# Attention: the causal mask on diagonal score tiles moves from mask matmuls before the exponential to a GpSimd select on the probabilities after it

A Trainium2 kernel in raw Bass, reviewed for correctness before it was run.

## The reference

~~~python
import numpy as np
import jax
import jax.numpy as jnp
def _softmax(x, axis=-1):
    return jax.nn.softmax(x, axis=axis)
def _gelu(x):
    return jax.nn.gelu(x, approximate=True)
def _silu(x):
    return jax.nn.silu(x)
def _sigmoid(x):
    return jax.nn.sigmoid(x)
def _layernorm(x, axis=-1, eps=1e-05):
    m = jnp.mean(x, axis=axis, keepdims=True)
    v = jnp.var(x, axis=axis, keepdims=True)
    return (x - m) / jnp.sqrt(v + eps)
def _scatter_add(tgt, idx, src, axis=0):
    return tgt.at[idx].add(src)
def _segment_sum(src, seg, n):
    return jax.ops.segment_sum(src, seg, n)
kernel_name = 'mk_macaron_d2_jaxref_r8_b5838c'
def setup_inputs(seed: int=0):
    np.random.seed(seed)
    _w = jnp.asarray
    def _L0_attn_setup():
        import jax, jax.numpy as jnp
        import numpy as np
        import math
        N_EMBD = 256
        N_HEADS = 16
        HEAD_DIM = N_EMBD // N_HEADS
        CTX = 256
        def alibi_bias(seq_len: int, n_heads: int) -> jnp.ndarray:
            i = jnp.arange(seq_len)[:, None]
            j = jnp.arange(seq_len)[None, :]
            pos = jnp.where(j <= i, (j - i).astype(jnp.float32), 0.0)
            slopes = 2.0 ** (-8.0 / jnp.arange(1, n_heads + 1, dtype=jnp.float32))
            return slopes[:, None, None] * pos[None, :, :]
        def causal_mask(seq_len: int) -> jnp.ndarray:
            i = jnp.arange(seq_len)[:, None]
            j = jnp.arange(seq_len)[None, :]
            return jnp.where(j > i, -jnp.inf, 0.0).astype(jnp.float32)
        key = jax.random.key(seed)
        k_x, k_qkv, k_o = jax.random.split(key, 3)
        scale = 1.0 / math.sqrt(N_EMBD)
        x = jax.random.normal(k_x, (2, CTX, N_EMBD), dtype=jnp.float32)
        W_qkv = jax.random.normal(k_qkv, (N_EMBD, 3 * N_EMBD), dtype=jnp.float32) * scale
        W_o = jax.random.normal(k_o, (N_EMBD, N_EMBD), dtype=jnp.float32) * scale
        return {'x': x, 'W_qkv': W_qkv, 'W_o': W_o}
    _L0_attn_in = _L0_attn_setup()
    def _L0_ffn_setup():
        import jax, jax.numpy as jnp
        import numpy as np
        GROUP_SIZE = 64
        def ternary_quant(w_fp32, g=GROUP_SIZE):
            w = w_fp32.astype(jnp.bfloat16)
            w_g = w.reshape(-1, g)
            scale = jnp.clip(jnp.mean(jnp.abs(w_g), axis=-1, keepdims=True), 1e-08, None)
            q = jnp.clip(jnp.round(w_g / scale), -1, 1)
            w_hat = (q * scale).reshape(w.shape)
            return w + jax.lax.stop_gradient(w_hat - w)
        def rms_norm(x):
            eps = jnp.finfo(x.dtype).eps.astype(jnp.float32)
            xf = x.astype(jnp.float32)
            inv = jax.lax.rsqrt(jnp.mean(xf * xf, axis=-1, keepdims=True) + eps)
            return (xf * inv).astype(x.dtype)
        key = jax.random.key(seed)
        k1, k2, k3 = jax.random.split(key, 3)
        B, S, D = (2, 256, 256)
        H = 4 * D
        x = jax.random.normal(k1, (B, S, D), dtype=jnp.float32).astype(jnp.bfloat16)
        w_gate_up = jax.random.normal(k2, (2 * H, D), dtype=jnp.float32) * 0.02
        w_proj = jax.random.normal(k3, (D, H), dtype=jnp.float32) * 0.02
        return {'x': x, 'w_gate_up': w_gate_up, 'w_proj': w_proj}
    _L0_ffn_in = _L0_ffn_setup()
    def _L1_attn_setup():
        import jax, jax.numpy as jnp
        import numpy as np
        B, S, E = (2, 256, 256)
        H = 16
        D = E // H
        def _rope(x):
            s, d = (x.shape[1], x.shape[3])
            pos = jnp.arange(s, dtype=jnp.float32)[:, None]
            theta = jnp.repeat(-jnp.arange(0, d, 2, dtype=jnp.float32) / d, 2)
            theta = jnp.power(10000.0, theta)
            angles = pos * theta[None, :]
            cos = jnp.cos(angles)[None, :, None, :]
            sin = jnp.sin(angles)[None, :, None, :]
            x_shift = jnp.stack((-x[..., 1::2], x[..., ::2]), axis=-1).reshape(x.shape)
            return x * cos + x_shift * sin
        key = jax.random.key(seed)
        ks = jax.random.split(key, 9)
        sc = 1.0 / np.sqrt(E)
        return {'x': jax.random.normal(ks[0], (B, S, E), jnp.float32), 'Wq': jax.random.normal(ks[1], (E, E), jnp.float32) * sc, 'bq': jax.random.normal(ks[2], (E,), jnp.float32) * 0.01, 'Wk': jax.random.normal(ks[3], (E, E), jnp.float32) * sc, 'bk': jax.random.normal(ks[4], (E,), jnp.float32) * 0.01, 'Wv': jax.random.normal(ks[5], (E, E), jnp.float32) * sc, 'bv': jax.random.normal(ks[6], (E,), jnp.float32) * 0.01, 'Wo': jax.random.normal(ks[7], (E, E), jnp.float32) * sc, 'bo': jax.random.normal(ks[8], (E,), jnp.float32) * 0.01}
    _L1_attn_in = _L1_attn_setup()
    def _L1_ffn_setup():
        import jax, jax.numpy as jnp
        import numpy as np
        def _sparsify_2to4(h):
            B, S, I = h.shape
            g = h.reshape(B, S, I // 4, 4)
            a = jnp.abs(g)
            _, idx = jax.lax.top_k(a, 2)
            pos = jnp.arange(4)
            mask = (pos == idx[..., 0:1]) | (pos == idx[..., 1:2])
            return (g * mask.astype(g.dtype)).reshape(B, S, I)
        key = jax.random.key(seed)
        k1, k2, k3, k4 = jax.random.split(key, 4)
        B, S, H, I = (4, 256, 256, 1024)
        x = jax.random.normal(k1, (B, S, H), dtype=jnp.float32)
        w_gate = jax.random.normal(k2, (H, I), dtype=jnp.float32) / np.sqrt(H)
        w_up = jax.random.normal(k3, (H, I), dtype=jnp.float32) / np.sqrt(H)
        w_down = jax.random.normal(k4, (I, H), dtype=jnp.float32) / np.sqrt(I)
        return {'x': x, 'w_gate': w_gate, 'w_up': w_up, 'w_down': w_down}
    _L1_ffn_in = _L1_ffn_setup()
    _d = {'L0_attn_x': _L0_attn_in['x'], 'L0_attn_W_qkv': _L0_attn_in['W_qkv'], 'L0_attn_W_o': _L0_attn_in['W_o'], 'L0_ffn_w_gate_up': _L0_ffn_in['w_gate_up'], 'L0_ffn_w_proj': _L0_ffn_in['w_proj'], 'L1_attn_Wq': _L1_attn_in['Wq'], 'L1_attn_bq': _L1_attn_in['bq'], 'L1_attn_Wk': _L1_attn_in['Wk'], 'L1_attn_bk': _L1_attn_in['bk'], 'L1_attn_Wv': _L1_attn_in['Wv'], 'L1_attn_bv': _L1_attn_in['bv'], 'L1_attn_Wo': _L1_attn_in['Wo'], 'L1_attn_bo': _L1_attn_in['bo'], 'L1_ffn_w_gate': _L1_ffn_in['w_gate'], 'L1_ffn_w_up': _L1_ffn_in['w_up'], 'L1_ffn_w_down': _L1_ffn_in['w_down']}
    _x0 = _d['L0_attn_x']
    _d['L0_attn_x'] = jax.random.normal(jax.random.fold_in(jax.random.key(seed), 1), (1, 2048, 256), dtype=_x0.dtype)
    del _x0
    return _d
def reference(L0_attn_x, L0_attn_W_qkv, L0_attn_W_o, L0_ffn_w_gate_up, L0_ffn_w_proj, L1_attn_Wq, L1_attn_bq, L1_attn_Wk, L1_attn_bk, L1_attn_Wv, L1_attn_bv, L1_attn_Wo, L1_attn_bo, L1_ffn_w_gate, L1_ffn_w_up, L1_ffn_w_down):
    def _L0_attn_ref(x, W_qkv, W_o):
        import jax, jax.numpy as jnp
        import numpy as np
        import math
        N_EMBD = 256
        N_HEADS = 16
        HEAD_DIM = N_EMBD // N_HEADS
        CTX = 256
        def alibi_bias(seq_len: int, n_heads: int) -> jnp.ndarray:
            i = jnp.arange(seq_len)[:, None]
            j = jnp.arange(seq_len)[None, :]
            pos = jnp.where(j <= i, (j - i).astype(jnp.float32), 0.0)
            slopes = 2.0 ** (-8.0 / jnp.arange(1, n_heads + 1, dtype=jnp.float32))
            return slopes[:, None, None] * pos[None, :, :]
        def causal_mask(seq_len: int) -> jnp.ndarray:
            i = jnp.arange(seq_len)[:, None]
            j = jnp.arange(seq_len)[None, :]
            return jnp.where(j > i, -jnp.inf, 0.0).astype(jnp.float32)
        bsz, seq_len, n_embd = x.shape
        qkv = jnp.einsum('bsd,de->bse', x, W_qkv)
        q, k, v = jnp.split(qkv, 3, axis=-1)
        def to_heads(t):
            return t.reshape(bsz, seq_len, N_HEADS, HEAD_DIM).transpose(0, 2, 1, 3)
        q, k, v = (to_heads(q), to_heads(k), to_heads(v))
        attn = jnp.einsum('bhqd,bhkd->bhqk', q, k) / math.sqrt(HEAD_DIM)
        attn = attn + alibi_bias(seq_len, N_HEADS)[None] + causal_mask(seq_len)[None, None]
        attn = jax.nn.softmax(attn, axis=-1)
        y = jnp.einsum('bhqk,bhkd->bhqd', attn, v)
        y = y.transpose(0, 2, 1, 3).reshape(bsz, seq_len, n_embd)
        return jnp.einsum('bsd,de->bse', y, W_o)
    def _L0_ffn_ref(x, w_gate_up, w_proj):
        import jax, jax.numpy as jnp
        import numpy as np
        GROUP_SIZE = 64
        def ternary_quant(w_fp32, g=GROUP_SIZE):
            w = w_fp32.astype(jnp.bfloat16)
            w_g = w.reshape(-1, g)
            scale = jnp.clip(jnp.mean(jnp.abs(w_g), axis=-1, keepdims=True), 1e-08, None)
            q = jnp.clip(jnp.round(w_g / scale), -1, 1)
            w_hat = (q * scale).reshape(w.shape)
            return w + jax.lax.stop_gradient(w_hat - w)
        def rms_norm(x):
            eps = jnp.finfo(x.dtype).eps.astype(jnp.float32)
            xf = x.astype(jnp.float32)
            inv = jax.lax.rsqrt(jnp.mean(xf * xf, axis=-1, keepdims=True) + eps)
            return (xf * inv).astype(x.dtype)
        wq_gu = ternary_quant(w_gate_up)
        gu = jnp.einsum('bsd,hd->bsh', x, wq_gu)
        gate, up = jnp.split(gu, 2, axis=-1)
        h = jax.nn.silu(gate) * up
        hn = rms_norm(h)
        wq_p = ternary_quant(w_proj)
        return jnp.einsum('bsh,dh->bsd', hn, wq_p)
    def _L1_attn_ref(x, Wq, bq, Wk, bk, Wv, bv, Wo, bo):
        import jax, jax.numpy as jnp
        import numpy as np
        B, S, E = (2, 256, 256)
        H = 16
        D = E // H
        def _rope(x):
            s, d = (x.shape[1], x.shape[3])
            pos = jnp.arange(s, dtype=jnp.float32)[:, None]
            theta = jnp.repeat(-jnp.arange(0, d, 2, dtype=jnp.float32) / d, 2)
            theta = jnp.power(10000.0, theta)
            angles = pos * theta[None, :]
            cos = jnp.cos(angles)[None, :, None, :]
            sin = jnp.sin(angles)[None, :, None, :]
            x_shift = jnp.stack((-x[..., 1::2], x[..., ::2]), axis=-1).reshape(x.shape)
            return x * cos + x_shift * sin
        b, s, e = x.shape
        xq = (jnp.einsum('bse,fe->bsf', x, Wq) + bq).reshape(b, s, H, D)
        xk = (jnp.einsum('bse,fe->bsf', x, Wk) + bk).reshape(b, s, H, D)
        xv = (jnp.einsum('bse,fe->bsf', x, Wv) + bv).reshape(b, s, H, D)
        xq = _rope(xq)
        xk = _rope(xk)
        scores = jnp.einsum('bqhd,bkhd->bhqk', xq, xk) / jnp.sqrt(jnp.float32(D))
        causal = jnp.triu(jnp.ones((s, s), bool), k=1)
        scores = jnp.where(causal[None, None], -jnp.inf, scores)
        attn = jax.nn.softmax(scores, axis=-1)
        out = jnp.einsum('bhqk,bkhd->bqhd', attn, xv).reshape(b, s, e)
        return jnp.einsum('bse,fe->bsf', out, Wo) + bo
    def _L1_ffn_ref(x, w_gate, w_up, w_down):
        import jax, jax.numpy as jnp
        import numpy as np
        def _sparsify_2to4(h):
            B, S, I = h.shape
            g = h.reshape(B, S, I // 4, 4)
            a = jnp.abs(g)
            _, idx = jax.lax.top_k(a, 2)
            pos = jnp.arange(4)
            mask = (pos == idx[..., 0:1]) | (pos == idx[..., 1:2])
            return (g * mask.astype(g.dtype)).reshape(B, S, I)
        h = jax.nn.silu(jnp.einsum('bsh,hi->bsi', x, w_gate)) * jnp.einsum('bsh,hi->bsi', x, w_up)
        h_sparse = _sparsify_2to4(h)
        return jnp.einsum('bsi,ih->bsh', h_sparse, w_down)
    x = L0_attn_x
    x = x + 0.5 * _L0_ffn_ref(_layernorm(x, axis=-1), L0_ffn_w_gate_up, L0_ffn_w_proj)
    x = x + _L0_attn_ref(_layernorm(x, axis=-1), L0_attn_W_qkv, L0_attn_W_o)
    x = x + 0.5 * _L0_ffn_ref(_layernorm(x, axis=-1), L0_ffn_w_gate_up, L0_ffn_w_proj)
    x = x + 0.5 * _L1_ffn_ref(_layernorm(x, axis=-1), L1_ffn_w_gate, L1_ffn_w_up, L1_ffn_w_down)
    x = x + _L1_attn_ref(_layernorm(x, axis=-1), L1_attn_Wq, L1_attn_bq, L1_attn_Wk, L1_attn_bk, L1_attn_Wv, L1_attn_bv, L1_attn_Wo, L1_attn_bo)
    x = x + 0.5 * _L1_ffn_ref(_layernorm(x, axis=-1), L1_ffn_w_gate, L1_ffn_w_up, L1_ffn_w_down)
    return x
_drawn_inputs = setup_inputs
def setup_inputs(seed=0):
    import zlib
    import numpy as np
    out = dict(_drawn_inputs(seed))
    spreads = {}
    factors = {'L1_attn_bq': 59.876, 'L1_attn_bk': 64.0, 'L1_attn_bv': 5.875, 'L1_attn_bo': 6.016}
    for name, (base, spread) in spreads.items():
        noise = np.random.default_rng([zlib.crc32(name.encode()), seed]).standard_normal(out[name].shape)
        drawn = base * np.exp(spread * noise) if base else spread * noise
        out[name] = jnp.asarray(drawn.astype(out[name].dtype))
    for name, factor in factors.items():
        out[name] = (out[name] * factor).astype(out[name].dtype)
    return out
~~~

## The kernel before

This version passed the check below.

Parts that the change does not touch are left out, as marked.

~~~python
from collections import namedtuple
from contextlib import ExitStack
import numpy as np
import concourse.bass as bass
from concourse import mybir
F32 = mybir.dt.float32
F32R = mybir.dt.float32r
BF16 = mybir.dt.bfloat16
ALU = mybir.AluOpType
ACT = mybir.ActivationFunctionType
AX = mybir.AxisListType
P = 128
TOK = 2048
D = 256
NT = TOK // P
BLK = 512
NB = TOK // BLK
TPB = BLK // P
KD = D // P
HEADS = 16
HD = D // HEADS
HID = 4 * D
NCH = HID // P
GCH = 4
GROUP = 64
HG = 4
NG = HEADS // HG
VW = 32
NPAIR = HEADS // 2
HALF = P // 2
Q_PARTS = (0, 0, 1)
K_PARTS = (0, 1, 0)
SECS = len(Q_PARTS)
XROW = 2 * HD
MROWS = 3
LN_EPS = 1e-5
RMS_EPS = float(np.finfo(np.float32).eps)
NEG = -3.0e38
def ds(a, n):
    return bass.ds(a, n)
def named(g, nc, prefix, names):
    sems = [nc.alloc_semaphore(name=f"{prefix}_{n}") for n in names.split()]
# ... lines 43 to 60 left out
LN_SEMS = "stat aggr var rstd xn tr xhi xlo"
# ... lines 62 to 99 left out
def setup_phase(nc, g, a):
    NW = KD * 2 * HID + NCH * D
    C = 512
    with ExitStack() as ctx:
        s = named(g, nc, "set", "cst xin w0 w1 w2 wb ab sums sc big neg mag wh df done misc")
        raw = ctx.enter_context(nc.sbuf_tensor("set_raw", [P, NW], F32))
        wb = ctx.enter_context(nc.sbuf_tensor("set_wb", [P, NW], BF16))
        ab = ctx.enter_context(nc.sbuf_tensor("set_abs", [P, NW], BF16))
        ones = ctx.enter_context(nc.sbuf_tensor("set_ones", [P, P], BF16))
        sc = ctx.enter_context(nc.sbuf_tensor("set_scale", [P, NW], BF16))
        SL = 4
        mag = ctx.enter_context(nc.sbuf_tensor("set_mag", [P, SL, C], BF16))
        what = ctx.enter_context(nc.sbuf_tensor("set_what", [P, SL, C], BF16))
# ... lines 113 to 115 left out
        def _(e):
# ... lines 117 to 121 left out
            e.dma_start(g.x[:, :, :], a["x"].rearrange("(t p) d -> p t d", p=P)).then_inc(s.xin, 16)
            e.dma_start(g.tri[:, :], a["tri"]).then_inc(s.xin, 16)
            for to, of in [("kx", "in_kx"), ("qx_alibi", "in_qx_alibi"), ("qx_rope", "in_qx_rope")]:
                e.dma_start(a[to], a[of]).then_inc(s.xin, 16)
            e.wait_ge(s.xin, 80)
        @block.gpsimd
        def _(e):
# ... lines 129 to 132 left out
            for c in range(n):
                cs = slice(c * C, (c + 1) * C)
                e.wait_ge(s.wh, c + 1)
                e.tensor_tensor(what[:, c % SL, :], what[:, c % SL, :], wb[:, cs], ALU.subtract).then_inc(s.df, 1)
# ... lines 137 to 149 left out
        def _(e):
            e.wait_ge(s.cst, 17)
            for c in range(n):
# ... lines 153 to 155 left out
                e.matmul(g.ps[:, c % 4, :], ones[:, :], ab[:, c * C:(c + 1) * C],
                         start=True, stop=True).then_inc(s.sums, 1)
        @block.vector
        def _(e):
# ... lines 160 to 162 left out
            for c in range(n):
                cs = slice(c * C, (c + 1) * C)
                h = c % SL
                e.wait_ge(s.sums, c + 1)
# ... lines 167 to 182 left out
def split_phase(nc, g, name, splits, loads=(), small=()):
    with ExitStack() as ctx:
        s = named(g, nc, name, "w hi lo sm")
        C = 1024
# ... lines 187 to 213 left out
def ffn_phase(nc, g, name, ternary, out=None, ahead=()):
# ... lines 215 to 217 left out
    with ExitStack() as ctx:
        s = named(g, nc, name, names)
        def sb(n, shape, dt):
            return ctx.enter_context(nc.sbuf_tensor(f"{name}_{n}", shape, dt))
# ... lines 222 to 235 left out
        else:
# ... lines 237 to 243 left out
            slots, TB = (0, 2, 4, 0, 2, 4, 0, 4), 2
        xp, hp = [g.xh, g.xl], [hh, hl]
        block = ctx.enter_context(nc.Block())
        @block.tensor
        def _(e):
            def gate_up(b, c):
# ... lines 250 to 253 left out
                elif not (is_first(b) and c < 3) and c != 1:
                    e.wait_ge(s.mul, n - 1 if c in (0, NCH - 1) else n - 2)
                for half in range(2):
                    col = half * HID + c * P
                    for k in range(KD):
                        if c == 0 and half == 0:
                            e.wait_ge(s.xlo, b * KD + k + 1)
                        for q, (w, x) in enumerate(terms):
                            ins = e.matmul(g.ps[:, slots[c] + half, :], w_up[w][:, k, col:col + P], xp[x][:, k, :],
                                           start=k == 0 and q == 0, stop=k == KD - 1 and q == len(terms) - 1)
                ins.then_inc(s.gu, 1)
            def down(b, u, tiles=range(TPB)):
# ... lines 266 to 268 left out
                for j in tiles:
                    todo = [(i, w, x) for i in range(GCH) for w, x in terms]
                    for q, (i, w, x) in enumerate(todo):
                        ins = e.matmul(g.ps[:, 6 + j // 2, (j % 2) * D:(j % 2 + 1) * D], hp[x][:, u, i, j * P:(j + 1) * P],
                                       w_dn[w][:, u * GCH + i, :], start=u == 0 and q == 0 and j % 2 == 0,
                                       stop=u == 1 and q == len(todo) - 1, skip_group_check=True)
                if j == TPB - 1:
                    ins.then_inc(s.dn if u else s.dnh, 1)
            def squares(b):
                e.wait_ge(s.sqc, b * NCH + NCH)
                for j in range(TPB):
                    for u in range(2):
                        ins = e.matmul(g.ps[:, 4, j:j + 1], ssq[:, u, j * P:(j + 1) * P], g.one_col[:, :],
                                       start=j == 0 and u == 0, stop=u == 1, skip_group_check=True)
                ins.then_inc(s.sqs, 1)
            def transposes(b):
# ... lines 285 to 365 left out
        def _(e):
# ... lines 367 to 377 left out
            PAIRS = [(0, 1), (0, 2), (0, 3), (1, 2), (1, 3), (2, 3)]
            def choose(b, u, i):
                un = b * 2 + u
                if i == 0:
                    e.wait_ge(s.abs, b * NCH + u * GCH + GCH)
# ... lines 383 to 386 left out
                elif i == 2:
                    e.wait_ge(s.cmp, 2 * un + 2)
                    e.tensor_tensor(rank[:, 0, :], win[:, 0, :], win[:, 1, :], ALU.add)
                    e.tensor_tensor(rank[:, 1, :], win[:, 3, :], win[:, 4, :], ALU.add)
                    e.tensor_tensor(rank[:, 2, :], win[:, 5, :], win[:, 1, :], ALU.subtract)
                    e.tensor_tensor(rank[:, 3, :], win[:, 2, :], win[:, 4, :], ALU.add).then_inc(s.sum, 1)
                else:
                    e.wait_ge(s.sum, un + 1)
                    e.tensor_tensor(rank[:, 0, :], rank[:, 0, :], win[:, 2, :], ALU.add)
                    e.tensor_tensor(rank[:, 1, :], rank[:, 1, :], win[:, 0, :], ALU.subtract)
                    e.tensor_tensor(rank[:, 2, :], rank[:, 2, :], win[:, 3, :], ALU.subtract)
                    e.tensor_tensor(rank[:, 3, :], rank[:, 3, :], win[:, 5, :], ALU.add).then_inc(s.rank, 1)
                    e.wait_ge(s.rank, un + 1)
                    for m, (bound, op) in enumerate([(1.5, ALU.is_gt), (0.5, ALU.is_gt), (-0.5, ALU.is_gt), (1.5, ALU.is_lt)]):
                        e.scalar_tensor_tensor(out=ab[:, u, m, :], in0=rank[:, m, :], scalar=bound, in1=h32[:, u, m, :],
# ... lines 402 to 507 left out
def projections(nc, g, name, rope, a, sb, splits, small):
# ... lines 509 to 514 left out
    NM = 4
    NS = 6 if rope else 5
    parts = sb("parts", [P, NS, 2, BLK], F32R)
    C = 1024
    splits = [(splits[0], wqkv_h, wqkv_l), (splits[1], g.wo_h, g.wo_l)]
# ... lines 520 to 524 left out
    terms = [(0, 0), (0, 1), (1, 0)]
    cp = [s.cp0, s.cp1, s.cp2, s.cp3, s.cp4, s.cp5]
    def section(sec):
        return sec * HD + (sec == 2) * (g.bias_rows + MROWS)
    def slot(b, m):
        return (b * NM + m) % NS
    def stored(b, m):
        return 16 * ((b * NM + m) // NS + 1)
    def tensor(e):
        def transposes(b):
            e.wait_ge(s.xn, b + 1)
            pe_transpose(e, g, s, b, lambda j, k: g.xn[:, j, k * P:(k + 1) * P])
        def body(b):
# ... lines 538 to 556 left out
            for j in range(TPB):
# ... lines 558 to 562 left out
                if rope:
                    ins = e.matmul(dst, g.one_row[:, :], g.brow[:, 0:D], start=False, stop=True)
                if j % 2:
                    ins.then_inc(s.v, 1)
# ... lines 567 to 574 left out
    def scalar(e):
        def body(b):
            for m in range(NM):
                if rope:
                    e.wait_ge(s.zc, b * NM + m + 1)
                else:
                    e.wait_ge(s.qk, b * NM + m + 1)
                if b * NM + m >= NS:
                    e.wait_ge(cp[slot(b, m)], stored(b, m) - 16)
                e.activation(parts[:, slot(b, m), 0, :], z[:, m, :] if rope else g.ps[:, 2 + m, :], ACT.Copy).then_inc(s.p0, 1)
            for v in range(2):
# ... lines 586 to 631 left out
            raw, hi, lo = splits[i]
            e.wait_ge(s.whi, q + 1)
            e.tensor_tensor(lo[:, c:c + m], raw[:, c:c + m], hi[:, c:c + m].bitcast(F32), ALU.subtract).then_inc(s.wlo, 1)
        dve_lo(e, g, s, 0)
        if small:
            e.wait_ge(s.sm, 16 * len(small))
        for b in range(NB):
            body(b)
    def gpsimd(e):
        e.memset(g.v[:, :, :, HD:HD + 1], 1.0).then_inc(s.vinit, 1)
        def body(b):
            if not is_last(b):
                pool_rstd(e, g, s, b + 1)
            for m in range(NM if rope else 0):
                e.wait_ge(s.za, 2 * (b * NM + m + 1))
                e.tensor_tensor(z[:, m, :], z[:, m, :], zb[:, m % 2, :], ALU.add).then_inc(s.zc, 1)
        pool_rstd(e, g, s, 0)
        for b in range(NB):
            body(b)
    def sync(e, first_queries):
        def tables(b):
            for t in range(2):
                e.dma_start(cs[:, t, :], a["rope"][t, :, ds(b * BLK, BLK)]).then_inc(s.tab, 16)
        def load_k(b):
            for c in range(NM // 2, NM):
                e.wait_ge(cp[slot(b, c)], stored(b, c))
            for sec in range(SECS):
                src = a["qk_scratch"][K_PARTS[sec], 1, :, ds(b * BLK, BLK)].rearrange("(h r d) t -> r d h t", r=2, d=HD)
                for r in range(2):
                    row = r * HALF + section(sec)
                    e.dma_start(g.kt[row:row + HD, :, ds(b * BLK, BLK)].bitcast(F32), src[r]).then_inc(s.kl, 16)
        for dst, src in small:
            e.dma_start(dst, src).then_inc(s.sm, 16)
        if rope:
            tables(0)
        for r in range(2):
            e.dma_start(g.kt[r * HALF + XROW:r * HALF + XROW + g.bias_rows + MROWS, :, :].bitcast(F32),
                        a["kx"][8 - g.bias_rows:].rearrange("x (h r) t -> r x h t", r=2)[r]).then_inc(s.vtab, 16)
        for b in range(NB):
            for m in range(NM):
                if rope and m == NM - 1 and b < NB - 1:
                    e.wait_ge(s.za, 2 * NM * (b + 1))
                    tables(b + 1)
                e.wait_ge(s.r1, b * NM + m + 1)
                dst = a["qk_scratch"][:, m // 2, m % 2 * P:(m % 2 + 1) * P, b * BLK:(b + 1) * BLK]
                e.dma_start(dst.rearrange("a p t -> p a t"), parts[:, slot(b, m), :, :].bitcast(F32)).then_inc(cp[slot(b, m)], 16)
                if m == 0 and b:
                    load_k(b - 1)
                if m == 1 and b == NB - 2:
                    first_queries(e, 0)
                if m == 1 and b == NB - 1:
                    first_queries(e, 1)
        load_k(NB - 1)
    def queries_stored(e, b):
        for m in range(NM // 2):
            e.wait_ge(cp[slot(b, m)], stored(b, m))
    def parts_stored(e):
        for n in range(NM * NB - NS, NM * NB):
            e.wait_ge(cp[slot(n // NM, n % NM)], stored(n // NM, n % NM))
    def keys_loaded(e, b):
        if b == 0:
            e.wait_ge(s.vtab, 32)
        e.wait_ge(s.kl, 16 * 2 * SECS * (b + 1))
    def banks_read(e):
        if rope:
            e.wait_ge(s.za, 2 * NM * NB)
        else:
            e.wait_ge(s.r1, NM * NB)
        e.wait_ge(s.vev, 2 * NB)
        e.wait_ge(s.vinit, 1)
    return Projections(tensor, scalar, vector, gpsimd, sync, queries_stored, parts_stored, keys_loaded, banks_read)
def attention_phase(nc, g, name, rope, a, qx, splits, small):
    names = "ql qrest amm mx cfin cm cp ct ctc cdma st ex pv ose ot ri"
    with ExitStack() as ctx:
        s = named(g, nc, name, names)
        def sb(n, shape, dt, c=ctx):
            return c.enter_context(nc.sbuf_tensor(f"{name}_{n}", shape, dt))
        qt = sb("qt", [P, NPAIR, BLK], F32R)
        g.v = sb("v", [P, NT, HEADS, HD + 1], F32)
        with ExitStack() as before:
            kv = projections(nc, g, f"{name}_kv", rope, a, lambda n, shape, dt: sb(f"kv_{n}", shape, dt, before), splits, small)
        mrow = XROW + g.bias_rows
        PB = 3
        mp = sb("maxima", [P, 2, HG, TPB, NB], F32)
        cneg = sb("cneg", [P, HG, TPB], F32)
        crem = sb("crem", [P, HG, TPB], F32)
        crow = sb("crow", [P, TPB, MROWS * HG], BF16)
        ctt = sb("ct", [MROWS * HG, BLK], F32R)
        osb = sb("o", [P, BLK], F32)
        rinv = sb("rinv", [P, TPB, HG], F32)
        pr = sb("probs", [P, PB, HG, BLK], F32)
        SB, OB = 3, 7
        QLOAD = (2 * SECS + 2) * 16
        STEPS = [(qb, hg) for qb in range(NB) for hg in range(NG)]
        NS = len(STEPS)
        first = [0]
        mbase = [0]
        for qb, _ in STEPS:
            first.append(first[-1] + TPB * (qb + 1))
            mbase.append(mbase[-1] + HG // 2 * TPB * (qb + 1))
        UNITS = first[-1]
        LAG, LEAD = 3, 4
        PLACES = 2 * UNITS + LAG
        def where(unit):
            st = max(i for i in range(NS) if first[i] <= unit)
            return st, unit - first[st]
        def maxima_place(st):
            return max(0, 2 * (first[st] - LEAD))
        def row_place(st):
            return maxima_place(st) + 2
        def out_place(st):
            return 2 * first[st + 1] + LAG + 1
        def due(p):
            for st in range(NS):
                end = maxima_place(st)
                if p < end:
                    begin = maxima_place(st - 1)
                    return mbase[st] + -(-(mbase[st + 1] - mbase[st]) * (p - begin) // (end - begin))
            return mbase[NS]
        def max_item(k):
            st = max(i for i in range(NS) if mbase[i] <= k)
            qb = STEPS[st][0]
            p, rest = divmod(k - mbase[st], TPB * (qb + 1))
            t, c = divmod(rest, qb + 1)
            return st, qb, p, t, c, BLK if c < qb else (t + 1) * P
        def rows_of(h):
            return slice(h % 2 * HALF, h % 2 * HALF + g.krows)
        def key_tile(st, u):
            qb = STEPS[st][0]
            return (TPB * qb + u, u * P) if u < TPB else (u - TPB, 0)
        def pv_halves(off):
            w = BLK - off
            return [(off, off + w // 2), (off + w // 2, BLK)] if w > 2 * P else [(off, BLK), None]
        def slot_bank(r):
            return SB + 2 * (r % 2)
        block = ctx.enter_context(nc.Block())
        @block.tensor
        def _(e):
            kv.tensor(e)
            kv.banks_read(e)
            free = [None, None]
            ring = 0
            read = 0
            def open_slot():
                if free[ring % 2] is not None:
                    e.wait_ge(*free[ring % 2])
                return slot_bank(ring)
            def close_slot(sem, value):
                nonlocal ring
                free[ring % 2] = (sem, value)
                ring += 1
            def max_products(k):
                nonlocal read
                st, qb, p, t, c, w = max_item(k)
                hg = STEPS[st][1]
                if k == mbase[st]:
                    if qb == 0:
                        e.wait_ge(s.qrest if hg else s.ql, QLOAD)
                    else:
                        e.wait_ge(s.ql, QLOAD * (NG * (qb - 1) + hg + 2))
                    if hg == 0:
                        kv.keys_loaded(e, qb)
                bank = open_slot()
                pair = hg * HG // 2 + p
                for x in range(2):
                    half = slice(x * HALF, (x + 1) * HALF)
                    for m in range(2 if c == qb else 0):
                        e.matmul(g.ps[:, bank + x, w - P:w], g.tri[half, (2 + m) * P:(3 + m) * P],
                                 g.tri[half, m * P:(m + 1) * P], start=m == 0, stop=False, skip_group_check=True)
                for x in range(2):
                    e.matmul(g.ps[:, bank + x, 0:w], qt[rows_of(x), pair, t * P:(t + 1) * P],
                             g.kt[rows_of(x), pair, c * BLK:c * BLK + w], start=c < qb, stop=True,
                             skip_group_check=c == qb).then_inc(s.amm, 1)
                read += 1
                close_slot(s.mx, read)
            def scores(un, half):
                st, u = where(un)
                kt, off = key_tile(st, u)
                hp = STEPS[st][1] * HG // 2 + half
                if u == 0 and half == 0:
                    e.wait_ge(s.cdma, 32 * (st + 1))
                for x in range(2):
                    i = 4 * un + 2 * half + x
                    rows = slice(x * HALF, (x + 1) * HALF)
                    if i >= SB:
                        e.wait_ge(s.ex, i - SB + 1)
                    for c in range(2 if u < TPB else 0):
                        e.matmul(g.ps[:, i % SB, off:off + P], g.tri[rows, c * P:(c + 1) * P],
                                 g.tri[rows, (2 + c) * P:(3 + c) * P], start=c == 0, stop=False, skip_group_check=True)
                    e.matmul(g.ps[:, i % SB, off:BLK], g.kt[rows_of(x), hp, kt * P:(kt + 1) * P],
                             qt[rows_of(x), hp, off:BLK], start=u >= TPB, stop=True,
                             skip_group_check=u < TPB).then_inc(s.st, 1)
            def values(un, half):
                st, u = where(un)
                kt, off = key_tile(st, u)
                tiles = first[st + 1] - first[st]
                cols = pv_halves(off)[half]
                if half == 0:
                    e.wait_ge(s.ex, 4 * un + 4)
                    if u == 0 and st:
                        e.wait_ge(s.ose, st)
                if cols is None:
                    return
                lo, hi = cols
                for h in range(HG):
                    ins = e.matmul(g.ps[h * VW:h * VW + HD + 1, OB, lo:hi], g.v[:, kt, STEPS[st][1] * HG + h, :],
                                   pr[:, un % PB, h, lo:hi], start=u == 0 and half == 0, stop=u == tiles - 1,
                                   skip_group_check=True)
                if hi == BLK:
                    ins.then_inc(s.pv, 1)
            def maxima_rows(st):
                e.wait_ge(s.cfin, st + 1)
                psb = g.ps[:, open_slot(), :].bitcast(BF16)
                for t in range(TPB):
                    ins = e.transpose(psb[0:MROWS * HG, t * P:(t + 1) * P], crow[:, t, :], g.identb[:, :])
                ins.then_inc(s.ct, 1)
                close_slot(s.ctc, st + 1)
            def output(st):
                nonlocal read
                e.wait_ge(s.ose, st + 1)
                bank = open_slot()
                for t in range(TPB):
                    ins = e.transpose(g.ps[:, bank, t * P:(t + 1) * P], osb[:, t * P:(t + 1) * P], g.ident[:, :])
                ins.then_inc(s.ot, 1)
                read += 1
                close_slot(s.mx, read)
            for k in range(due(0)):
                max_products(k)
            maxima_rows(0)
            for p in range(PLACES):
                if p < 2 * UNITS:
                    scores(p // 2, p % 2)
                for k in range(due(p), due(p + 1)):
                    max_products(k)
                for st in range(1, NS):
                    if p == row_place(st):
                        maxima_rows(st)
                for st in range(NS - 1):
                    if p == out_place(st):
                        output(st)
                if p >= LAG:
                    values((p - LAG) // 2, (p - LAG) % 2)
            output(NS - 1)
        @block.vector
        def _(e):
            kv.vector(e)
            ring = 0
            read = 0
            def maxima(k):
                nonlocal ring, read
                st, qb, p, t, c, w = max_item(k)
                bank = slot_bank(ring)
                e.wait_ge(s.amm, 2 * k + 2)
                e.tensor_reduce(mp[:, st % 2, 2 * p:2 * p + 2, t, c], g.ps[:, bank:bank + 2, 0:w], AX.X, ALU.max).then_inc(s.mx, 1)
                ring += 1
                read += 1
                if k + 1 == mbase[st + 1]:
                    finish_maxima(st)
            def finish_maxima(st):
                qb = STEPS[st][0]
                e.wait_ge(s.mx, read)
                if st:
                    e.wait_ge(s.cfin, st)
                e.tensor_reduce(cneg[:, :, :].rearrange("p h t -> p (h t)"),
                                mp[:, st % 2, :, :, 0:qb + 1].rearrange("p h t c -> p (h t) c"), AX.X, ALU.max,
                                negate=True).then_inc(s.cm, 1)
            def normalise(st):
                nonlocal ring, read
                e.wait_ge(s.ot, st + 1)
                if st == NS - 1:
                    e.wait_ge(s.mx, read)
                po = g.ps[:, slot_bank(ring), :].rearrange("p (t h w) -> p t h w", t=TPB, h=HG)
                e.reciprocal(rinv[:, :, :], po[:, :, :, HD]).then_inc(s.ri, 1)
                e.wait_ge(s.ri, st + 1)
                yv = g.y[:, st * TPB:(st + 1) * TPB, :].rearrange("p t (h d) -> p t h d", h=HG)
                e.tensor_tensor(yv, po[:, :, :, 0:HD], rinv[:, :, :].unsqueeze(3).broadcast_to([P, TPB, HG, HD]),
                                ALU.mult).then_inc(s.mx, 1)
                ring += 1
                read += 1
            for k in range(due(0)):
                maxima(k)
            ring += 1
            for p in range(PLACES):
                for k in range(due(p), due(p + 1)):
                    maxima(k)
                for st in range(1, NS):
                    if p == row_place(st):
                        ring += 1
                for st in range(NS - 1):
                    if p == out_place(st):
                        normalise(st)
            normalise(NS - 1)
            e.wait_ge(s.mx, read)
        @block.gpsimd
        def _(e):
            kv.gpsimd(e)
            cr = crow[:, :, :].rearrange("p t (r a h) -> p a h r t", r=2, a=MROWS)
            whole, rest = [t[:, :, :].rearrange("p (h r) t -> p h r t", r=2) for t in (cneg, crem)]
            for st in range(NS):
                e.wait_ge(s.cm, st + 1)
                if st:
                    e.wait_ge(s.ct, st)
                e.tensor_copy(cr[:, 0], whole).then_inc(s.cp, 1)
                e.wait_ge(s.cp, 3 * st + 1)
                e.tensor_tensor(rest, whole, cr[:, 0], ALU.subtract).then_inc(s.cp, 1)
                e.wait_ge(s.cp, 3 * st + 2)
                e.tensor_copy(cr[:, 1], rest).then_inc(s.cp, 1)
                e.wait_ge(s.cp, 3 * st + 3)
                e.tensor_tensor(cr[:, 2], rest, cr[:, 1], ALU.subtract).then_inc(s.cfin, 1)
        @block.scalar
        def _(e):
            kv.scalar(e)
            ring = due(0)
            def rows(st, bank):
                e.wait_ge(s.ct, st + 1)
                if st:
                    e.wait_ge(s.cdma, 32 * st)
                psb = g.ps[:, bank, :].bitcast(BF16)
                e.activation(ctt[:, :], psb[0:MROWS * HG, 0:BLK], ACT.Copy).then_inc(s.ctc, 1)
            def exps(un, half):
                st, u = where(un)
                off = key_tile(st, u)[1]
                for x in range(2):
                    h = 2 * half + x
                    i = 4 * un + h
                    e.wait_ge(s.st, i + 1)
                    if h == 0 and un >= PB:
                        e.wait_ge(s.pv, un - PB + 1)
                    if h == 0 and un == 1:
                        kv.parts_stored(e)
                    e.activation(pr[:, un % PB, h, off:BLK], g.ps[:, i % SB, off:BLK], ACT.Exp,
                                 scale=HD ** -0.5).then_inc(s.ex, 1)
            def copy_out(st):
                e.wait_ge(s.pv, first[st + 1])
                if st:
                    e.wait_ge(s.ot, st)
                e.activation(osb[:, :], g.ps[:, OB, :], ACT.Copy).then_inc(s.ose, 1)
            rows(0, slot_bank(ring))
            ring += 1
            for p in range(PLACES):
                if p < 2 * UNITS:
                    exps(p // 2, p % 2)
                ring += due(p + 1) - due(p)
                for st in range(1, NS):
                    if p == row_place(st):
                        rows(st, slot_bank(ring))
                        ring += 1
                for st in range(NS - 1):
                    if p == out_place(st):
                        ring += 1
                    if p == 2 * first[st + 1] + LAG - 1:
                        copy_out(st)
            copy_out(NS - 1)
        @block.sync
        def _(e):
            def load_q(qb, hg, n, loaded):
                pairs, toks = slice(hg // 2, (hg + n) // 2), slice(qb * BLK, (qb + 1) * BLK)
                for sec in range(SECS):
                    src = a["qk_scratch"][Q_PARTS[sec], 0, hg * HD:(hg + n) * HD, toks].rearrange("(h r d) t -> r d h t", r=2, d=HD)
                    for r in range(2):
                        row = r * HALF + sec * HD + (sec == 2) * (g.bias_rows + MROWS)
                        e.dma_start(qt[row:row + HD, pairs, :].bitcast(F32), src[r]).then_inc(loaded, 16)
                for r in range(2):
                    e.dma_start(qt[r * HALF + XROW:r * HALF + mrow + MROWS, pairs, :].bitcast(F32),
                                qx[:, hg:hg + n, toks].rearrange("x (h r) t -> r x h t", r=2)[r]).then_inc(loaded, 16)
            def rows(st):
                hg = STEPS[st][1]
                e.wait_ge(s.ctc, st + 1)
                for r in range(2):
                    e.dma_start(qt[r * HALF + mrow:r * HALF + mrow + MROWS, hg * HG // 2:(hg + 1) * HG // 2, :].bitcast(F32),
                                ctt[r * MROWS * HG // 2:(r + 1) * MROWS * HG // 2, :].bitcast(F32)).then_inc(s.cdma, 16)
            def first_queries(e, rest):
                if rest:
                    load_q(0, HG, HEADS - HG, s.qrest)
                else:
                    kv.queries_stored(e, 0)
                    load_q(0, 0, HG, s.ql)
            kv.sync(e, first_queries)
            rows(0)
            for st in range(NS):
                qb, hg = STEPS[st]
                if st < NS - 1:
                    rows(st + 1)
                if qb < NB - 1:
                    e.wait_ge(s.st, 4 * first[st + 1])
                    e.wait_ge(s.ql, QLOAD * (st + 1))
                    if st == 1:
                        e.wait_ge(s.qrest, QLOAD)
                    kv.queries_stored(e, qb + 1)
                    load_q(qb + 1, hg * HG, HG, s.ql)
            e.wait_ge(s.cdma, 32 * NS)
def project_phase(nc, g, name, bias, loads=()):
    with ExitStack() as ctx:
        s = named(g, nc, name, "tr xhi xlo o res" + (" w0 w1 whi wlo" if loads else ""))
        def sb(n, shape, dt):
            return ctx.enter_context(nc.sbuf_tensor(f"{name}_{n}", shape, dt))
# ... lines 1028 to 1030 left out
        C = 1024
        splits = [(loads[0][2], g.wgu_h, g.wgu_l), (loads[1][2], g.wdn_h, g.wdn_l)] if loads else []
        cuts = [(i, slice(c, c + C)) for i, (raw, _, _) in enumerate(splits) for c in range(0, raw.shape[1], C)]
        block = ctx.enter_context(nc.Block())
        @block.tensor
        def _(e):
            yv = g.y[:, :, :].rearrange("p (b a t) c -> p b a t c", b=NB, a=NG)
            def transposes(b):
                if b >= 2:
                    e.wait_ge(s.xlo, (b - 1) * KD)
                for a in range(NG):
                    k, r = a // (NG // KD), a % (NG // KD) * HG * HD
                    for j in range(TPB):
                        ins = e.matmul(g.ps[r:r + HG * HD, 2 * (b % 2) + k, j * P:(j + 1) * P], yv[:, b, a, j, :],
                                       g.ident[:, :], start=True, stop=True)
                ins.then_inc(s.tr, 1)
            def project(b):
                e.wait_ge(s.xlo, b * KD + KD)
                for j in range(TPB):
# ... lines 1050 to 1055 left out
                    if bias:
                        ins = e.matmul(g.ps[:, 4 + j, 0:D], g.one_row[:, :], g.brow[:, D:2 * D], start=False, stop=True)
                    ins.then_inc(s.o, 1)
            transposes(0)
# ... lines 1060 to 1108 left out
def build(nc, a, out):
    with ExitStack() as ctx:
        def sb(n, shape, dt, c=ctx):
            return c.enter_context(nc.sbuf_tensor(n, shape, dt))
        g = Shared()
        g.sems = []
        g.ps = ctx.enter_context(nc.psum_tensor("psum", [P, 8, 512], F32))
        g.x = sb("x_resident", [P, NT, D], F32)
        g.cst = sb("consts", [P, 2 * P + BLK], F32)
        g.tri = sb("tri", [P, 4 * P], BF16)
        g.ident = g.cst[:, 0:P]
        g.identb = sb("identb", [P, P], BF16)
# ... lines 1121 to 1147 left out
        with ExitStack() as c:
            g.wt = sb("w_ternary", [P, KD * 2 * HID + NCH * D], F32R, c)
            setup_phase(nc, g, a)
            ffn_phase(nc, g, "ffn0a", True, ahead=attention_loads(False))
            attention("l0", False, c)
            project_phase(nc, g, "l0_out", False)
            ffn_phase(nc, g, "ffn0b", True, ahead=[gate_up_load])
        recycle(nc, g)
        with ExitStack() as c:
            down_load = (kmajor(a["w_dn1"]), (NCH, D))
            with ExitStack() as c2:
                ffn_weights(c2, 1)
                with ExitStack() as c3:
                    raw_down = sb("raw_down1", [P, NCH * D], F32, c3)
                    split_phase(nc, g, "ffn1w", [(raw, g.wgu_h, g.wgu_l), (raw_down[:, :], g.wdn_h, g.wdn_l)],
                                loads=[down_load + (raw_down[:, :],)])
                ffn_phase(nc, g, "ffn1a", False, ahead=attention_loads(True))
            attention("l1", True, c)
            ffn_weights(c, 2)
            with ExitStack() as c2:
                raw_up, raw_down = sb("raw_up2", [P, KD * 2 * HID], F32, c2), sb("raw_down2", [P, NCH * D], F32, c2)
                project_phase(nc, g, "l1_out", True, [gate_up_load[:2] + (raw_up[:, :],), down_load + (raw_down[:, :],)])
            ffn_phase(nc, g, "ffn1b", False, out)
def shape_constants():
    f32 = np.float32
# ... lines 1173 to 1175 left out
    mask = np.zeros((P, BLK), f32)
    mask[:, BLK - P:] = np.where(k > q, f32(NEG), f32(0))
    groups = (q // GROUP == k // GROUP).astype(f32)
    consts = np.concatenate([ident, mask, groups], axis=1)
    later = np.where(q > k, f32(NEG), f32(0)).astype(f32)
    tri = np.concatenate([np.concatenate([m[c * HALF:(c + 1) * HALF]] * 2, axis=0) for m in (ident, later) for c in range(2)], axis=1)
    slope = (f32(4) * f32(2) ** (f32(-8) / np.arange(1, HEADS + 1, dtype=f32))).astype(f32)
    high = (slope.view(np.uint32) & np.uint32(0xFFFFF000)).view(f32)
# ... lines 1184 to 1194 left out
    angle = (np.arange(TOK, dtype=f32)[:, None] * theta[None, :]).astype(f32)
    sign = np.where(np.arange(HD) % 2 == 0, f32(-1), f32(1))
    rope = np.stack([np.tile(np.cos(angle).T, (P // HD, 1)), np.tile((np.sin(angle) * sign).T, (P // HD, 1))])
    return {"consts": consts, "tri": tri.astype(bf), "in_kx": kx, "in_qx_alibi": qx,
            "in_qx_rope": np.zeros((MROWS, HEADS, TOK), f32), "rope": rope.astype(f32)}
def kernel(**inputs):
# ... lines 1201 to 1222 left out
    arrays = {n: _np.ascontiguousarray(v) for n, v in arrays.items()}
    nc = _bacc.Bacc("TRN2", target_bir_lowering=False, num_devices=1)
    a = {n: nc.dram_tensor(f"in_{n}", v.shape, _mybir.dt.from_np(v.dtype), kind="ExternalInput").ap() for n, v in arrays.items()}
    a["qk_scratch"] = nc.dram_tensor("qk_scratch", (2, 2, D, TOK), F32, kind="Internal").ap()
    for n in ("kx", "qx_alibi", "qx_rope"):
        a[n] = nc.dram_tensor(n, arrays[f"in_{n}"].shape, F32, kind="Internal").ap()
    out = nc.dram_tensor("out_x", (TOK, D), _mybir.dt.float32, kind="ExternalOutput").ap()
# ... lines 1230 to 1233 left out
~~~

## The change

The score pass no longer spends two extra matmuls per head and diagonal tile to add a large negative triangle in PSUM. Each score tile becomes a single matmul. After ScalarE has written the exponentials, GpSimd clears the entries whose key lies after the query with `affine_select`, two heads at a time, and a new semaphore `mk` releases the value matmuls. The three-part split of the row maxima stays on GpSimd and is interleaved with the masking at the places where each step's maxima are finished.

~~~diff
--- before.py
+++ after.py
@@ -700,9 +700,9 @@
         e.wait_ge(s.vev, 2 * NB)
         e.wait_ge(s.vinit, 1)
     return Projections(tensor, scalar, vector, gpsimd, sync, queries_stored, parts_stored, keys_loaded, banks_read)
 def attention_phase(nc, g, name, rope, a, qx, splits, small):
-    names = "ql qrest amm mx cfin cm cp ct ctc cdma st ex pv ose ot ri"
+    names = "ql qrest amm mx cfin cm cp ct ctc cdma st ex mk pv ose ot ri"
     with ExitStack() as ctx:
         s = named(g, nc, name, names)
         def sb(n, shape, dt, c=ctx):
             return c.enter_context(nc.sbuf_tensor(f"{name}_{n}", shape, dt))
@@ -811,24 +811,21 @@
                 if u == 0 and half == 0:
                     e.wait_ge(s.cdma, 32 * (st + 1))
                 for x in range(2):
                     i = 4 * un + 2 * half + x
-                    rows = slice(x * HALF, (x + 1) * HALF)
                     if i >= SB:
                         e.wait_ge(s.ex, i - SB + 1)
-                    for c in range(2 if u < TPB else 0):
-                        e.matmul(g.ps[:, i % SB, off:off + P], g.tri[rows, c * P:(c + 1) * P],
-                                 g.tri[rows, (2 + c) * P:(3 + c) * P], start=c == 0, stop=False, skip_group_check=True)
                     e.matmul(g.ps[:, i % SB, off:BLK], g.kt[rows_of(x), hp, kt * P:(kt + 1) * P],
-                             qt[rows_of(x), hp, off:BLK], start=u >= TPB, stop=True,
-                             skip_group_check=u < TPB).then_inc(s.st, 1)
+                             qt[rows_of(x), hp, off:BLK], start=True, stop=True).then_inc(s.st, 1)
             def values(un, half):
                 st, u = where(un)
                 kt, off = key_tile(st, u)
                 tiles = first[st + 1] - first[st]
                 cols = pv_halves(off)[half]
                 if half == 0:
                     e.wait_ge(s.ex, 4 * un + 4)
+                    if u < TPB:
+                        e.wait_ge(s.mk, 2 * (TPB * st + u + 1))
                     if u == 0 and st:
                         e.wait_ge(s.ose, st)
                 if cols is None:
                     return
@@ -926,9 +923,10 @@
         def _(e):
             kv.gpsimd(e)
             cr = crow[:, :, :].rearrange("p t (r a h) -> p a h r t", r=2, a=MROWS)
             whole, rest = [t[:, :, :].rearrange("p (h r) t -> p h r t", r=2) for t in (cneg, crem)]
-            for st in range(NS):
+            zero = e.to_reg(0.0)
+            def three_parts(st):
                 e.wait_ge(s.cm, st + 1)
                 if st:
                     e.wait_ge(s.ct, st)
                 e.tensor_copy(cr[:, 0], whole).then_inc(s.cp, 1)
@@ -937,8 +935,21 @@
                 e.wait_ge(s.cp, 3 * st + 2)
                 e.tensor_copy(cr[:, 1], rest).then_inc(s.cp, 1)
                 e.wait_ge(s.cp, 3 * st + 3)
                 e.tensor_tensor(cr[:, 2], rest, cr[:, 1], ALU.subtract).then_inc(s.cfin, 1)
+            def causal(un, half):
+                u = where(un)[1]
+                if u < TPB:
+                    e.wait_ge(s.ex, 4 * un + 2 * half + 2)
+                    diagonal = pr[:, un % PB, 2 * half:2 * half + 2, u * P:(u + 1) * P]
+                    e.affine_select(diagonal, diagonal, [[0, 2], [1, P]], ALU.is_ge, zero, base=0,
+                                    channel_multiplier=-1).then_inc(s.mk, 1)
+            three_parts(0)
+            for p in range(2 * UNITS):
+                for st in range(1, NS):
+                    if p == maxima_place(st):
+                        three_parts(st)
+                causal(p // 2, p % 2)
         @block.scalar
         def _(e):
             kv.scalar(e)
             ring = due(0)
~~~

## The check

The check is the build for the chip, then a run in the instruction-level simulator with its race detector on. The run must end, and the outputs must be finite and agree with the reference within bounds. The ways it can end:

A. it passes
B. a data race: two accesses to the same memory (SBUF, PSUM or DRAM) that nothing orders, a PSUM bank conflict among them
C. a semaphore race: a wait that different increments can meet, or an increment or clear that is not ordered with a wait and can change what the wait sees
D. deadlock or hang: instructions wait on each other for ever, whether the build finds the cycle, the simulator stops, or the run times out
E. NaN or inf turns up in an output or on the way
F. wrong values: finite, but they differ from the reference by more than the check allows
G. a read of memory that was never written or still holds another tile's data, or an access out of bounds
H. the build refuses the kernel: no space, an operand or instruction that the hardware rules do not allow, or a check of the builder such as low-precision accumulation
I. the chip stops the program with an error

## The review, before the run

**Mask geometry.** `pr` has keys on partitions and queries on columns. The pattern `[[0, 2], [1, P]]` with `channel_multiplier=-1` and `ALU.is_ge` keeps column − partition ≥ 0, which is query ≥ key. The slice `u * P:(u + 1) * P` is the diagonal block, because `key_tile` gives `off = u * P` for `u < TPB`. Columns to its right are wholly causal. Safe.

**`pr` ordering.**
- ScalarE writes the slot, and GpSimd waits for `s.ex` at `4 * un + 2 * half + 2`, which covers exactly the two heads it edits.
- TensorE waits for `s.mk` at `2 * (TPB * st + u + 1)`. Each step makes 4 units × 2 halves = 8 increments, all from GpSimd in order, so the count is exact.
- ScalarE reuses the slot after `s.pv >= un - PB + 1`. Those value matmuls had already waited for `mk`, so the GpSimd write is ordered transitively. Units with a `None` second half wait for both masks in half 0.

**PSUM.** The score matmul now has `start=True, stop=True` over `off:BLK`, the same columns that ScalarE reads. The wait `s.ex >= i - SB + 1` is unchanged. `pr` is in SBUF, so GpSimd may touch it.

**Deadlock.**
- `maxima_place(0)` and `maxima_place(1)` are both 0, and `due(0)` is `mbase[2]`. `three_parts(0)` runs first and raises `cfin`, which frees `finish_maxima(1)` and `maxima_rows(0)`. `three_parts(1)` then gets its `cm` and `ct` before any score is needed.
- Later, `three_parts(st)` needs exponentials only up to place `maxima_place(st) - 1`. TensorE asks for `cfin` at `maxima_place(st) + 2`, after issuing those scores.
- `values` at place p needs masks up to p − 2. Vector work for those masks depends on TensorE places no later than p − 3. No cycle found.

**Numerics, the least trusted place.** The maxima are still taken over masked scores, since `max_products` keeps its `g.tri` matmuls. The subtracted maximum therefore covers only keys up to the query. The exponential now runs on unmasked entries: `e.activation(pr[:, un % PB, h, off:BLK], g.ps[:, i % SB, off:BLK], ACT.Exp, scale=HD ** -0.5)`.

In L0 the ALiBi term comes from bias rows in the same product. It must equal slope·(j − i) for causal pairs, so it continues as a positive number for j > i. The constant `slope` is 4·2^(−8/n), and the scale of 1/4 restores 2^(−8/n). For head 16 the slope is 0.7071. At the corner of a diagonal tile, j − i = 127 and the bias is 89.80. Float32 exp overflows above 88.72.

Distance 126 gives 89.09 and distance 125 gives 88.39. Head 15 at 127 gives 87.75. To this is added q·k/4 for the future key, minus the causal maximum. LayerNorm and the 1/√256 weights make q·k/4 roughly unit normal, so this term is about −0.7 ± 1.3.

The corner overflows more often than not, and a few entries per tile are expected to. Over 16 tiles that is about forty infinities in `pr`, first possible at step 3 (`qb = 0, hg = 3`). In the old version these entries held about −3e38 and became 0.

`affine_select` later replaces the infinities with 0, and the value matmul waits for it. If only final outputs were tested for finiteness, a true select would hide the overflow. A simulator that tests each instruction's result stops at this activation. If the select were computed as a product, inf·0 would give NaN. No clamp closes this. L1 has zero rows in `in_qx_rope`, so its scores stay far below the limit.

**Build.** One more semaphore and one GpSimd register from `e.to_reg(0.0)` look affordable. The three-dimensional fp32 in-place operand is ordinary. Whether `affine_select` accepts the register as fill cannot be read from the shown code.

Chances: A 30%, B 2%, C 1%, D 3%, E 56%, F 3%, G 1%, H 3%, I 1%.

Forecast: E

## The result

The version produced NaN or inf.

~~~text
NonfiniteError: dt.float32@psum_set:[[4096, 128], [1, 512]]_acted has 2 nonfinite elements, 0.0030517578125%
~~~

## Why

**The fault.** The change removes the two `g.tri` matmuls from `scores` and makes the product `start=True, stop=True`. The mask now comes only from `affine_select`, which waits on `s.ex` and so runs after the exponential. ScalarE therefore evaluates this line on future keys:

`e.activation(pr[:, un % PB, h, off:BLK], g.ps[:, i % SB, off:BLK], ACT.Exp, scale=HD ** -0.5)`

The subtracted row maximum does not cover those keys. `max_products` still adds the `g.tri` mask before the maxima are taken, so the maximum is over causal keys only. Nothing then bounds the exponent of a key after its query.

**The arithmetic.** In L0 the ALiBi term grows with distance. `slope` is 4·2^(−8/n), and `HD ** -0.5` is 1/4. For n = 16 that leaves 0.7071 per position. At the corner of a diagonal block the key is 127 positions ahead, which gives 89.8. Float32 exp overflows above about 88.72. The difference between the future key's q·k/4 and the causal maximum shifts this by a unit or so either way, so a few entries near the corner are the ones likely to overflow.

**The message.** 0.0030517578125% of 128 × 512 = 65536 elements is exactly 2. The view is a full PSUM bank of 512 columns, and `_acted` reads as the result of an activation.

A score tile has 512 columns only where `off` is 0, which means `u == 0` or `u >= TPB`. Tiles with `u >= TPB` hold only past keys, and the maxima cover those. Among the score tiles, that leaves the diagonal tile with `u == 0`.

The full-bank copy in `copy_out` fits badly. One infinity reaching the value product would spoil all 17 rows of that head and query, not 2 elements.

In the earlier version these entries held about −3e38 and became 0.

**Repair.** None is shown. The smallest one that the evidence supports is to put the mask back in front of the exponential in `scores`:

- the `rows` slice and the loop `for c in range(2 if u < TPB else 0)` with its `g.tri` matmul;
- `start=u >= TPB`, `stop=True`, `skip_group_check=u < TPB` on the product.

This cures the fault, because the exponent is again bounded for every column. The earlier version with these lines passed. The select would then change no value, and it can go together with `mk` and its wait, which returns the earlier version but for the form of the GpSimd loop. Keeping them beside the matmuls is not run. Restoring the matmuls only for L0, where the bias rows are non-zero, would keep some of the saving; that is also not run.

`mk` and its counts, the split into `three_parts` and its placing, and `to_reg(0.0)` have nothing to do with the overflow.

**Not settled.** The message gives no layer, step, head or element, and does not say whether the two values are inf or NaN. The rows of `kx` and `qx_alibi` are left out, so the linear growth for future keys is inferred from `slope` and the reference. No run shows whether the rest of the changed version is right.

## On a chip

Possibly only the checker objects: by the code, `pr` is read only by the select and by the value matmuls, and those wait for `s.mk`, so a select that truly replaces the entry would discard the overflow. The Trainium skill's page on ScalarE activation tables sends inputs past a function's high threshold to a saturation cubic and does not give its value for exp, and nothing shown says how the select treats an infinity, so harm on a chip is neither shown nor excluded.

## The review in hindsight

The review was right. The deciding step was to follow the bias past the diagonal: "At the corner of a diagonal tile, j − i = 127 and the bias is 89.80. Float32 exp overflows above 88.72." It had first noted that the maxima are still masked while the exponential is not. It also saw that the later select hides the infinity from the output but not from a test of each instruction. Two elements in one full-width tile fit its estimate of a few entries per tile.

Two details were loose. "First possible at step 3" is a likelihood, not a bound: head 12 reaches 80.0 at the corner, and only the spread of q·k/4 keeps it below the limit. The offset of "about −0.7 ± 1.3" was applied to every query, although query 0 has a single causal key and its maximum is simply its own score. Neither changes the conclusion.

The review does not say what the 30% for passing rests on. The route to a pass that it names is a check of final outputs only, while case E as stated includes a non-finite value on the way.

## What to carry to other kernels

When a mask moves from before an exponential to after it, bound the exponent of the entries that will be thrown away. A maximum taken over the kept entries says nothing about them. A linear distance bias that is negative for allowed pairs turns positive for masked ones, so multiply the steepest slope by the largest masked distance in a tile, add how far the rest of a masked score can exceed the subtracted maximum, and compare the sum with the point where exp overflows in the dtype. Zeroing a value later does not help where each instruction's result is tested for finiteness.
